# A change to a kernel

A Trainium2 kernel in raw Bass for eight cores. Each change is traced through the code before it is run; then its result is given, and at the end why.

## The inputs

From the reference program:

~~~python
kernel_name = 'mk_seq_preln_d1_jaxref_1024_600205'
def setup_inputs(seed: int = 0):
    np.random.seed(seed)
    _w = jnp.asarray
    def _L0_attn_setup():
        import jax, jax.numpy as jnp
        import numpy as np
        MAX_DISTANCE = 10
        BIAS_SCALE = 0.01
        def distance_bias(seq_len, dtype):
            pos = jnp.arange(seq_len, dtype=dtype)
            d = jnp.abs(pos[None, :] - pos[:, None])
            return jnp.clip(d, 0, MAX_DISTANCE) * BIAS_SCALE
        key = jax.random.key(seed)
        k1, k2 = jax.random.split(key)
        B, S, D_IN, D_OUT = (4, 2048, 1024, 1024)
        x = jax.random.normal(k1, (B, S, D_IN), dtype=jnp.float32)
        W = jax.random.normal(k2, (D_OUT, D_IN), dtype=jnp.float32) * (1.0 / np.sqrt(D_IN))
        b = jnp.zeros((D_OUT,), dtype=jnp.float32)
        return {'x': x, 'W': W, 'b': b}
    _L0_attn_in = _L0_attn_setup()
    def _L0_ffn_setup():
        import jax, jax.numpy as jnp
        import numpy as np
        EPS = 1e-05
        @jax.custom_vjp
        def ste_quantize(w):
            scale = jnp.maximum(jnp.mean(jnp.abs(w)), EPS)
            return jnp.clip(jnp.round(w / scale), -1.0, 1.0)
        def _ste_fwd(w):
            return (ste_quantize(w), None)
        def _ste_bwd(_, g):
            return (g,)
        ste_quantize.defvjp(_ste_fwd, _ste_bwd)
        key = jax.random.key(seed)
        k1, k2 = jax.random.split(key)
        x = jax.random.normal(k1, (8, 8192, 1024), dtype=jnp.float32)
        weight = jax.random.normal(k2, (1024, 1024), dtype=jnp.float32) * 0.02
        return {'x': x, 'weight': weight}
    _L0_ffn_in = _L0_ffn_setup()
    _d = {
        "L0_attn_x": _L0_attn_in["x"],
        "L0_attn_W": _L0_attn_in["W"],
        "L0_attn_b": _L0_attn_in["b"],
        "L0_ffn_weight": _L0_ffn_in["weight"],
    }
    _x0 = _d["L0_attn_x"]
    _d["L0_attn_x"] = jax.random.normal(jax.random.fold_in(jax.random.key(seed), 1), (8, 4096, 1024), dtype=_x0.dtype)
    del _x0
    return _d
~~~

## The kernel

This version passes the check below. Parts that the changes do not touch are left out, as marked.

~~~python
import contextlib
import numpy as np
import concourse.bass as bass
import concourse.mybir as mybir
from concourse.bass_utils import run_bass_kernel_spmd
F32 = mybir.dt.float32
BF16 = mybir.dt.bfloat16
AF = mybir.ActivationFunctionType
ALU = mybir.AluOpType
AXX = mybir.AxisListType.X
P = 128
D = 1024
NH = D // P
S = 4096
NST = S // P
NCH = S // 512
EPS = 1e-5
MAXD = 10
BSCALE = 0.01
BWID = P + MAXD - 1
EPITCH = S + P
KiB = 1024
ARENA = 16512
ARENA_END = 229344
class Queue:
    def __init__(self, name, sem, chained):
        self.name = name
        self.sem = sem
        self.chained = chained
        self.n = 0
        self.ops = []
    def op(self, fn, *waits):
        self.n += 1
        self.ops.append((fn, waits, (self.sem, self.n), 1, None))
        return (self.sem, self.n)
    def dma(self, slot, fn, *waits):
        slot.v += 16
        self.ops.append((fn, waits, (slot.sem, slot.v), 16, None))
        return (slot.sem, slot.v)
    def last(self):
        return (self.sem, self.n)
    def emit(self, eng):
        seen = {}
        done = 0
        def wait(tok):
            sem, v = tok
            if v <= 0 or seen.get(sem.name, 0) >= v:
                return
            seen[sem.name] = v
            eng.wait_ge(sem, v)
        for fn, waits, post, amt, _ in self.ops:
            for tok in waits:
                if tok is not None:
                    wait(tok)
            if self.chained and amt == 1 and done:
                wait((self.sem, done))
            inst = fn(eng, wait)
            inst.then_inc(post[0], amt)
            if amt == 1:
                done = post[1]
class Slot:
    def __init__(self, sem):
        self.sem = sem
        self.v = 0
def build_nc():
    nc = bass.Bass("TRN2", target_bir_lowering=False,
                   detect_race_conditions=False)
    x_d = nc.dram_tensor("x", [S, D], F32, kind="ExternalInput").ap()
    wt_d = nc.dram_tensor("wt", [D, D], F32, kind="ExternalInput").ap()
    b_d = nc.dram_tensor("b", [D], F32, kind="ExternalInput").ap()
    ft_d = nc.dram_tensor("ft", [D, D], F32, kind="ExternalInput").ap()
    out_d = nc.dram_tensor("out", [S, D], F32, kind="ExternalOutput").ap()
    es_d = nc.dram_tensor("escr", [S, EPITCH], F32, kind="Internal").ap()
    with contextlib.ExitStack() as ctx:
        bank = [ctx.enter_context(nc.psum_tensor(f"pb{i}", [P, 512], F32))
                for i in range(6)]
        tbank = [ctx.enter_context(nc.psum_tensor(f"pt{i}", [P, 1024], BF16))
                 for i in range(2)]
        nviews = [0]
        def at(off, cols, dt, tag):
            nviews[0] += 1
            h = nc.alloc_sbuf_tensor_at(f"{tag}_{nviews[0]}", [P, cols], dt,
                                        offset=ARENA + off)
            size = cols * (4 if dt == F32 else 2)
            assert ARENA + off + size <= ARENA_END, (tag, off, size)
            return h[:, :]
        R_FT = 0
        R_F = 64 * KiB
        R_WT = 128 * KiB
        R_CM = 144 * KiB
        R_LN = 160 * KiB
        R_ER = 176 * KiB
        R_XB = 184 * KiB
        R_PT0 = 196 * KiB
        R_MISC = 204 * KiB
        fT = at(R_FT, NH * S, BF16, "fT")
        f_sb = at(R_F, NST * D, BF16, "f")
        wst = [at(R_F + (16 + 2 * i) * 2 * KiB, NH * P, F32, f"wst{i}")
               for i in range(NH)]
        WT = at(R_WT, NH * D, BF16, "WT")
        cmax = at(R_CM, S, F32, "cmax")
        lnb = [at(R_LN + i * 2 * KiB, D, BF16, f"lnb{i}") for i in range(2)]
        ln1T = at(R_LN + 4 * KiB, NH * 512, BF16, "ln1T")
        NER = 4
        ering = [at(R_ER + i * 2 * KiB, 512, F32, f"er{i}")
                 for i in range(NER)]
        xb = [at(R_XB + i * 4 * KiB, D, F32, f"xb{i}") for i in range(3)]
        xb.append(at(R_LN + 12 * KiB, D, F32, "xb3"))
        xe = [at(R_F + (16 + 4 * i) * KiB, D, F32, f"xe{i}")
              for i in range(4)]
        p31 = at(R_F + 28 * 2 * KiB, S, BF16, "p31")
        wqT = at(R_FT + 16 * KiB, NH * D, BF16, "wqT")
        eB = [at(R_LN, S, F32, "eB0"), at(R_WT, S, F32, "eB1"),
              at(R_FT, S, F32, "eB2")]
        p_sb = at(R_FT + 32 * KiB, S, BF16, "p")
        pT = [at(R_FT + 40 * KiB, S, BF16, "pTa"),
              at(R_PT0, S, BF16, "pTb")]
        xres = [at(R_FT + (48 + 4 * i) * KiB, D, F32, f"xres{i}")
                for i in range(2)]
        outb = at(R_FT + 56 * KiB, D, F32, "outb")
        ln2 = at(R_FT + 60 * KiB, D, BF16, "ln2")
        ln2T = at(R_FT + 62 * KiB, D, BF16, "ln2T")
        out1 = [at(R_ER + i * 4 * KiB, D, F32, f"o1{i}") for i in range(2)]
        acc = at(R_XB + 4 * KiB, 16 * P, F32, "acc")
        mo = [R_MISC]
        def misc(cols, dt, tag):
            o = (mo[0] + 31) // 32 * 32
            mo[0] = o + cols * (4 if dt == F32 else 2)
            return at(o, cols, dt, tag)
        idb = misc(P, BF16, "idb")
        idf = misc(P, F32, "idf")
        band = misc(BWID, F32, "band")
        tmp = misc(P, F32, "tmp")
# ... lines 134 to 138 left out
        def col(c, n=1):
            return st[:, c:c + n]
        BST, MV, STD, RSTD = 0, 24, 28, 30
        EPSC, ZERO, ONE2 = 32, 33, 34
        SCALE, HTH, NHTH, TOT = 36, 37, 38, 39
        RL, ABS8, ROWB, L31 = 40, 44, 52, 56
        def mksem(name):
            return ctx.enter_context(nc.semaphore(name))
        PE = Queue("tensor", mksem("pe"), False)
        DVE = Queue("vector", mksem("dve"), True)
        ACT = Queue("scalar", mksem("act"), True)
        POOL = Queue("gpsimd", mksem("pool"), True)
        SP = Queue("sync", mksem("sp"), False)
        sl_x = [Slot(mksem(f"dx{i}")) for i in range(8)]
        sl_w = [Slot(mksem(f"dw{i}")) for i in range(NH)]
        sl_b = Slot(mksem("db"))
        sl_e = [Slot(mksem(f"de{i}")) for i in range(NER)]
        sl_ekeep = [Slot(mksem(f"df{i}")) for i in range(16)]
        sl_row = [Slot(mksem(f"dr{i}")) for i in range(3)]
        sl_col = [Slot(mksem(f"dc{i}")) for i in range(3)]
        sl_res = [Slot(mksem(f"ds{i}")) for i in range(2)]
        sl_o = Slot(mksem("do"))
        POOL.op(lambda e, w: e.iota(
            tmp[:, :], [[1, P]], channel_multiplier=0,
            allow_small_or_imprecise_dtypes=True))
        POOL.op(lambda e, w: e.iota(
            band[:, :], [[1, BWID]], channel_multiplier=0,
            allow_small_or_imprecise_dtypes=True))
        t_iota = POOL.op(lambda e, w: e.iota(
            col(ROWB), [[1, 1]], base=0, channel_multiplier=1,
            allow_small_or_imprecise_dtypes=True))
        t_b = POOL.dma(sl_b, lambda e, w: e.dma_start(
            b_sb[:, :], b_d.rearrange("(c p) -> p c", p=P),
            allow_slow_non_contiguous=True))
# ... lines 173 to 181 left out
        def emit_band():
            DVE.op(lambda e, w: e.tensor_scalar(
                band[:, :], band[:, :], col(ROWB), -float(MAXD - 1),
                ALU.subtract, ALU.add))
            DVE.op(lambda e, w: e.tensor_scalar(
                fband2[:, :], band[:, :], -1.0, float(MAXD),
                ALU.mult, ALU.add))
            DVE.op(lambda e, w: e.tensor_scalar_add(
                band[:, :], band[:, :], float(MAXD)))
            DVE.op(lambda e, w: e.tensor_tensor(
                band[:, :], band[:, :], fband2[:, :], ALU.min))
            return DVE.op(lambda e, w: e.tensor_scalar(
                band[:, :], band[:, :], 0.0, -BSCALE, ALU.max, ALU.mult))
        fband2 = at(R_ER, BWID, F32, "band2")
        def warm(n):
            def t_warm(e, w):
                inst = None
                for _ in range(n):
                    inst = e.matmul(bank[0][:, 0:P], idf[:, :], idf[:, :],
                                    start=True, stop=True)
                return inst
            PE.op(t_warm, t_idf)
        warm(20)
        tfree = [None, None]
        tcount = [0]
        def tpack(srcs, waits, evac_q, dst, dst3, evac_waits):
            i = tcount[0] % 2
            tcount[0] += 1
            tb = tbank[i]
            def pe(e, w):
                inst = None
                for k, s_ in enumerate(srcs):
                    inst = e.transpose(tb[:, k * P:(k + 1) * P], s_, idb[:, :])
                return inst
            tp = PE.op(pe, tfree[i], t_idb, *waits)
            src = tb[:, 0:len(srcs) * P]
            if dst3:
                src = src.rearrange("p (c x) -> p c x", c=len(srcs))
            if evac_q is DVE:
                ev = DVE.op(lambda e, w: e.tensor_copy(dst, src), tp,
                            *evac_waits)
            else:
                ev = ACT.op(lambda e, w: e.copy(dst, src), tp, *evac_waits)
            tfree[i] = ev
            return tp, ev
        x_tok = {}
        apply_tok = {}
        xtr_tok = {}
        ln1T_tok = {}
        rstd_tok = {}
        fproj_pe = {}
        def xbuf(s):
            return xe[s - 4] if 4 <= s < 8 else xb[s % 4]
        def x_load(s):
            w = apply_tok.get(s - 8 if s < 12 else s - 4)
            k = s if s < 8 else s % 4
            x_tok[s] = SP.dma(sl_x[k], lambda e, w_: e.dma_start(
                xbuf(s)[:, :], x_d[s * P:(s + 1) * P, :]), w)
        def ln_moments(src, k, *waits):
            b0 = BST + 12 * k
            DVE.op(lambda e, w: e.bn_stats(col(b0, 6), src[:, 0:512]), *waits)
            DVE.op(lambda e, w: e.bn_stats(col(b0 + 6, 6), src[:, 512:1024]))
            return DVE.op(lambda e, w: e.bn_aggr(col(MV + 2 * k, 2),
                                                 col(b0, 12)))
        def ln_rstd(k, t):
            ACT.op(lambda e, w: e.activation(
                col(STD + k), col(MV + 2 * k + 1), AF.Ln, bias=col(EPSC),
                scale=1.0), t, t_const)
            return ACT.op(lambda e, w: e.activation(
                col(RSTD + k), col(STD + k), AF.Exp, bias=col(ZERO),
                scale=-0.5))
        def ln_stats(s):
            rstd_tok[s] = ln_rstd(s % 2, ln_moments(xbuf(s), s % 2, x_tok[s]))
        def ln_apply(s):
            k = s % 2
            apply_tok[s] = DVE.op(lambda e, w: e.tensor_scalar(
                lnb[k][:, :], xbuf(s)[:, :], col(MV + 2 * k),
                col(RSTD + k), ALU.subtract, ALU.mult),
                rstd_tok[s], xtr_tok.get(s - 2))
            if s < 4:
                x_load(s + 8)
            elif 8 <= s < NST - 4:
                x_load(s + 4)
        def xtrans(s, q=None):
            k, pos = s % 2, s % 4
            dst = ln1T.rearrange("p (c x) -> p c x", c=NH)[
                :, :, pos * P:(pos + 1) * P]
            srcs = [lnb[k][:, j * P:(j + 1) * P] for j in range(NH)]
            xtr_tok[s], ln1T_tok[s] = tpack(
                srcs, [apply_tok[s]], q or ACT, dst, True,
                [fproj_pe.get(s // 4 - 1)])
        cast_tok = {}
        fT_tok = {}
        fbank_free = [None, None]
        def w_load(h):
            sl_w[h].tok = SP.dma(sl_w[h], lambda e, w: e.dma_start(
                wst[h].rearrange("p (c x) -> p c x", c=NH),
                wt_d[:, h * P:(h + 1) * P].rearrange("(c p) x -> p c x", p=P)))
        def w_cast(h):
            cast_tok[h] = POOL.op(lambda e, w: e.tensor_copy(
                WT[:, h * D:(h + 1) * D], wst[h][:, :]), sl_w[h].tok)
        def fproj(c, h):
            bk = bank[4 + h % 2]
            def pe(e, w):
                inst = None
                for dc in range(NH):
                    inst = e.matmul(
                        bk[:, :], WT[:, h * D + dc * P:h * D + (dc + 1) * P],
                        ln1T[:, dc * 512:(dc + 1) * 512],
                        start=(dc == 0), stop=(dc == NH - 1))
                return inst
            tp = PE.op(pe, fbank_free[h % 2], cast_tok[h],
                       *[ln1T_tok[4 * c + i] for i in range(4)])
            fproj_pe[c] = tp
            base = h * S + c * 512
            fT_tok[(c, h)] = fbank_free[h % 2] = ACT.op(
                lambda e, w: e.activation(
                    fT[:, base:base + 512], bk[:, :], AF.Identity,
                    bias=b_sb[:, h:h + 1], scale=1.0), tp, t_b)
        f_tok = {}
        ftr_pe = {}
        def ftrans(s, *waits):
            srcs = [fT[:, h * S + s * P:h * S + (s + 1) * P]
                    for h in range(NH)]
            ftr_pe[s], f_tok[s] = tpack(srcs, [fT_tok[(s // 4, NH - 1)]], ACT,
                                f_sb[:, s * D:(s + 1) * D], False,
                                list(waits))
        ecount = [0]
        ebank_free = [None] * 4
        er_count = [0]
        er_free = [(None, None)] * NER
        store_toks = {}
        nq_of = {}
        e_last_dve = {}
        e_last_pe = [None]
        def egroup(I, q):
# ... lines 318 to 323 left out
            bk = bank[i]
            def pe(e, w):
                inst = None
                for h in range(NH):
                    w(fT_tok[(I // 4, h)])
                    inst = e.matmul(
                        bk[:, 0:n], fT[:, h * S + I * P:h * S + (I + 1) * P],
                        fT[:, h * S + c0:h * S + c0 + n],
                        start=(h == 0), stop=(h == NH - 1))
                return inst
# ... lines 334 to 367 left out
        def nq(I):
            return (I + 4) // 4
        MB, MC = bank[4], bank[5]
        negm_tok = {}
        mb_tok = {}
        mb_free = [None]
        mc_free = [None]
        def mfin_col(I, *waits):
            q = nq_of[I]
            k = q + (1 if I < NST - 1 else 0)
            if I < NST - 1:
                t = PE.op(lambda e, w: e.transpose(
                    MC[:, 0:P], cmax[:, I * P:(I + 1) * P], idf[:, :]),
                    mc_free[0], *waits)
                mc_free[0] = DVE.op(lambda e, w: e.reduce_max(
                    rm[:, I * 9 + q:I * 9 + q + 1], MC[:, 0:P], AXX), t)
            negm_tok[I] = DVE.op(lambda e, w: e.reduce_max(
                negm[:, I:I + 1], rm[:, I * 9:I * 9 + k], AXX, negate=True))
        tmp_free = [None]
        tmp_tok = {}
        def mfin_tmp(I):
            tmp_tok[I] = DVE.op(lambda e, w: e.tensor_scalar(
                tmp[:, :], idf[:, :], 0.0, negm[:, I:I + 1], ALU.mult,
                ALU.add), tmp_free[0])
        def mfin_row(I):
            t = tmp_tok[I]
            mb_tok[I] = tmp_free[0] = PE.op(lambda e, w: e.transpose(
                MB[:, 0:P], tmp[:, :], idf[:, :]), t, mb_free[0])
# ... lines 396 to 403 left out
        def eslot(I):
            return (NST - 1 - I) % 3
        def loadE(I):
            k = eslot(I)
            if I == NST - 3:
                free = [e_last_pe[0]]
            elif I == NST - 4:
                free = [exp_tok[NST - 1], sub_tok[NST - 2]] + store_toks[
                    NST - 1]
            elif I == NST - 5:
                free = [exp_tok[I + 3], expc_tok[I + 3]] + store_toks[NST - 2]
            else:
                free = [exp_tok[I + 3], expc_tok[I + 3]]
            n = (I + 1) * P
            stored = store_toks[I] if I >= NST - 4 else []
            row_tok[I] = SP.dma(sl_row[k], lambda e, w: e.dma_start(
                eB[k][:, 0:n], es_d[I * P:(I + 1) * P, 0:n]),
                *free, *stored)
            below = []
            if I >= NST - 5:
                for J in range(I + 1, NST):
                    below += store_toks[J]
            col_tok[I] = SP.dma(sl_col[k], lambda e, w: e.dma_start(
                eB[k][:, n:S].rearrange("p (j x) -> p j x", x=P),
                es_d[(I + 1) * P:S, I * P:(I + 1) * P].rearrange(
                    "(j p) x -> p j x", p=P)), *free, *below)
        def sub(I):
            n = NST - 1 - I
            dst = eB[eslot(I)][:, (I + 1) * P:S]
            src = dst
            if I == NST - 2:
                src = eB[0][:, I * P:(I + 1) * P]
            dst = dst.rearrange("p (j x) -> p j x", x=P)
            src = src.rearrange("p (j x) -> p j x", x=P)
            mbv = MB[:, 0:P].unsqueeze(1).broadcast_to([P, n, P])
            sub_tok[I] = mb_free[0] = DVE.op(lambda e, w: e.tensor_tensor(
                dst, src, mbv, ALU.add), col_tok.get(I), mb_tok[I])
        def prow(I):
            return p31 if I == NST - 1 else p_sb
        def exp_row(I):
            n = (I + 1) * P
            src = eB[eslot(I)][:, 0:n]
            exp_tok[I] = ACT.op(lambda e, w: e.activation(
                p_sb[:, 0:n], src, AF.Exp, bias=negm[:, I:I + 1],
                scale=1.0, accum_out=lrow[:, I:I + 1]),
                negm_tok[I], row_tok.get(I), ptr_pe.get(I + 1),
                e_last_pe[0])
        def exp_row31(g):
            c = slice(g * D, (g + 1) * D)
            exp_tok[NST - 1] = exp_tok[(NST - 1, g)] = ACT.op(
                lambda e, w: e.activation(
                    p31[:, c], eB[0][:, c], AF.Exp,
                    bias=negm[:, NST - 1:NST], scale=1.0,
                    accum_out=col(L31 + g)), negm_tok[NST - 1])
        def exp_col(I):
            if I == NST - 1:
                return
            n = (I + 1) * P
            k = eslot(I)
            expc_tok[I] = ACT.op(lambda e, w: e.activation(
                pT[I % 2][:, n:S], eB[k][:, n:S], AF.Exp, bias=col(ZERO),
                scale=1.0), sub_tok[I], av_pe.get(I + 2), e_last_pe[0])
        def npack(I):
            return (I + 8) // 8
# ... lines 468 to 505 left out
        def lmm(I):
            if I == NST - 1:
                return
            l_pe[I] = acc_free[0] = PE.op(lambda e, w: e.matmul(
                MC[:, 256:258], acc[:, 0:P], col(ONE2, 2), start=True,
                stop=True), csum_tok[I], mc_free[0])
        def rl(I):
            k = RL + I % 2
            if I == NST - 1:
                DVE.op(lambda e, w: e.reduce_sum(
                    col(k), col(L31, 4), AXX), exp_tok[I])
                rl_tok[I] = DVE.op(lambda e, w: e.reciprocal(col(k), col(k)))
                return
            mc_free[0] = DVE.op(lambda e, w: e.tensor_tensor(
                col(k), MC[:, 256:257], lrow[:, I:I + 1], ALU.add),
                l_pe[I], exp_tok[I])
            rl_tok[I] = DVE.op(lambda e, w: e.reciprocal(col(k), col(k)))
        out1_tok = {}
        res_tok = {}
        def res_load(I):
            free = [out1_tok.get((I + 2, 1)), e_last_pe[0]]
            res_tok[I] = SP.dma(sl_res[I % 2], lambda e, w: e.dma_start(
                xres[I % 2][:, :], x_d[I * P:(I + 1) * P, :]), *free)
        def av(I, nb, j0, j1):
            order = list(range(I + 1, NST)) + list(range(0, I + 1))
            def pe(e, w):
                inst = None
                for pos in range(j0, j1):
                    j = order[pos]
                    if j > I:
                        w(expc_tok[I])
                    else:
                        w(pT_tok[(I, j // 8)])
                    w(f_tok[j])
                    inst = e.matmul(
                        bank[nb][:, :], pT[I % 2][:, j * P:(j + 1) * P],
                        f_sb[:, j * D + nb * 512:j * D + (nb + 1) * 512],
                        start=(pos == 0), stop=(pos == NST - 1))
                return inst
            waits = []
            if j0 == 0:
                waits = [out1_tok.get((I + 1, nb)), ebank_free[nb]]
            av_pe[I] = PE.op(pe, *waits)
        def out1_half(I, nb):
            s0 = nb * 512
            out1_tok[(I, nb)] = DVE.op(lambda e, w: e.scalar_tensor_tensor(
                out1[I % 2][:, s0:s0 + 512], bank[nb][:, :],
                col(RL + I % 2), xres[I % 2][:, s0:s0 + 512],
                ALU.mult, ALU.add), av_pe[I], res_tok[I], rl_tok[I],
                *[t for r in er_free for t in r])
        ln2_rstd = {}
        ln2_tok = {}
        ln2T_pe = {}
        ln2T_tok = {}
        ffn_pe = {}
        fin_tok = {}
        o_tok = {}
        ln2_mom = {}
        def ln2_moments(I):
            ln2_mom[I] = ln_moments(out1[I % 2], I % 2)
        def ln2_apply(I):
            k = I % 2
            ln2_rstd[I] = ln_rstd(k, ln2_mom[I])
            ln2_tok[I] = DVE.op(lambda e, w: e.tensor_scalar(
                ln2[:, :], out1[k][:, :], col(MV + 2 * k), col(RSTD + k),
                ALU.subtract, ALU.mult), ln2_rstd[I], ln2T_pe.get(I + 1))
        def ln2_trans(I):
            srcs = [ln2[:, j * P:(j + 1) * P] for j in range(NH)]
            ln2T_pe[I], ln2T_tok[I] = tpack(
                srcs, [ln2_tok[I]], ACT, ln2T[:, :], False,
                [ffn_pe.get(I + 1)])
        wq_tok = [None]
        def ffn(I):
            for nb in range(2):
                bk = bank[2 + nb]
                def pe(e, w, nb=nb, bk=bk):
                    inst = None
                    for c in range(NH):
                        inst = e.matmul(
                            bk[:, :], ln2T[:, c * P:(c + 1) * P],
                            wqT[:, c * D + nb * 512:c * D + (nb + 1) * 512],
                            start=(c == 0), stop=(c == NH - 1))
                    return inst
                ffn_pe[I] = PE.op(pe, ln2T_tok[I], wq_tok[0],
                                  ebank_free[2 + nb], fin_tok.get((I + 1, nb)))
                ffn_pe[(I, nb)] = ffn_pe[I]
        def final(I):
            for nb in range(2):
                s0 = nb * 512
                fin_tok[(I, nb)] = DVE.op(
                    lambda e, w, s0=s0, nb=nb: e.scalar_tensor_tensor(
                        outb[:, s0:s0 + 512], bank[2 + nb][:, :], col(SCALE),
                        out1[I % 2][:, s0:s0 + 512], ALU.mult, ALU.add),
                    ffn_pe[(I, nb)], o_tok.get(I + 1))
            o_tok[I] = SP.dma(sl_o, lambda e, w: e.dma_start(
                out_d[I * P:(I + 1) * P, :], outb[:, :]), fin_tok[(I, 1)])
        def ft_load(i, c, free):
            return SP.dma(sl_x[i], lambda e, w: e.dma_start(
                xb[i][:, :], ft_d[c * P:(c + 1) * P, :]), free)
        ab_tok = {}
        ft_tok = {}
        def absum_load(c):
            free = ab_tok.get(c - 3) or apply_tok[NST - 4 + c % 3]
            ft_tok[c] = ft_load(c % 3, c, free)
        def absum(c):
            i = c % 3
            ab_tok[c] = ACT.op(lambda e, w: e.activation(
                xb[i][:, :], xb[i][:, :], AF.Abs, bias=col(ZERO), scale=1.0,
                accum_out=col(ABS8 + c)), ft_tok[c])
        def scale_prep():
            DVE.op(lambda e, w: e.reduce_sum(col(TOT), col(ABS8, 8), AXX),
                   ab_tok[7])
            t = DVE.op(lambda e, w: e.tensor_scalar(
                tmp[:, :], idf[:, :], 0.0, col(TOT), ALU.mult, ALU.add))
            tp = PE.op(lambda e, w: e.matmul(
                MB[:, 0:2], tmp[:, :], col(ONE2, 2), start=True, stop=True),
                t, fbank_free[0])
            tmp_free[0] = tp
            mb_free[0] = DVE.op(lambda e, w: e.tensor_scalar(
                col(SCALE), MB[:, 0:1], 1.0 / (D * D), EPS, ALU.mult,
                ALU.max), tp)
            DVE.op(lambda e, w: e.tensor_scalar_mul(
                col(HTH), col(SCALE), 0.5))
            return DVE.op(lambda e, w: e.tensor_scalar_mul(
                col(NHTH), col(SCALE), -0.5))
        q_tok = {}
        def quant_load(c):
            i = 2 * (c % 2)
            free = q_tok.get(c - 2) or ab_tok[6 if i == 0 else 5]
            ft_tok[8 + c] = ft_load(i, c, free)
        def quant(c):
            i = 2 * (c % 2)
            dst = wqT[:, c * D:(c + 1) * D]
            DVE.op(lambda e, w: e.tensor_scalar(
                dst, xb[i][:, :], col(NHTH), None, ALU.is_lt),
                ft_tok[8 + c], e_last_pe[0])
            q_tok[c] = DVE.op(lambda e, w: e.scalar_tensor_tensor(
                dst, xb[i][:, :], col(HTH), dst, ALU.is_gt, ALU.subtract))
            wq_tok[0] = q_tok[c]
            if c + 2 < NH:
                quant_load(c + 2)
        for s in range(4):
            x_load(s)
        for h in range(NH):
            w_load(h)
        for s in range(4, 8):
            x_load(s)
        for h in range(NH):
            w_cast(h)
        ln_stats(0)
        ln_stats(1)
        ln_apply(0)
        xtrans(0)
        warm(8)
        ln_apply(1)
        ln_stats(2)
        xtrans(1)
        warm(8)
        ln_apply(2)
        ln_stats(3)
        xtrans(2)
        warm(8)
        ln_apply(3)
        xtrans(3)
        emit_band()
        for c in range(NCH):
            nxt = 4 * (c + 1)
            more = c + 1 < NCH
            for h in range(NH):
                fproj(c, h)
                if more:
                    if h == 1:
                        ln_stats(nxt)
                    if h == 3:
                        ln_stats(nxt + 1)
                    if h == 4:
                        ln_apply(nxt)
                    if h == 6:
                        ln_apply(nxt + 1)
                        ln_stats(nxt + 2)
                elif h in (2, 4, 6):
                    absum(h // 2 - 1)
                    absum_load(h // 2 + 2)
            if more:
                groups = [(I, q) for I in range(4 * c, 4 * c + 4)
                          for q in range(nq(I))]
                def x2():
                    ln_apply(nxt + 2)
                    ln_stats(nxt + 3)
                packs = [
                    lambda: xtrans(nxt),
                    lambda: (xtrans(nxt + 1), x2()),
                    lambda: ftrans(4 * c),
                    lambda: (xtrans(nxt + 2), ln_apply(nxt + 3)),
                    lambda: ftrans(4 * c + 1),
                    lambda: xtrans(nxt + 3),
                    lambda: ftrans(4 * c + 2),
                    lambda: ftrans(4 * c + 3),
                ]
                done = 0
                for i, (I, q) in enumerate(groups):
                    egroup(I, q)
                    want = (i + 1) * len(packs) // len(groups)
                    while done < want:
                        packs[done]()
                        done += 1
                if c == NCH - 2:
                    for i in range(3):
                        absum_load(i)
            else:
                todo = {}
                def when(i, fn):
                    todo.setdefault(i, []).append(fn)
                groups = [(I, q) for I in (31, 30, 29, 28)
                          for q in range(nq(I))]
                for k in range(3, 8):
                    when(2 * k - 6, lambda k=k: absum(k))
                    if k + 3 < 8:
                        when(2 * k - 6, lambda k=k: absum_load(k + 3))
                when(10, scale_prep)
                when(11, lambda: (quant_load(0), quant_load(1)))
                when(9, lambda: mfin_col(31))
                for g in range(4):
                    when(9 + 3 * g, lambda g=g: exp_row31(g))
                    when(13 + 3 * g, lambda g=g: ptrans(
                        31, g, ACT if g % 2 else DVE))
                for k in range(4):
                    when(25 + 2 * k, lambda k=k: ftrans(28 + k, ptr_pe[31]))
                when(18, lambda: (mfin_col(30, e_last_dve[30]), mfin_tmp(30)))
                when(20, lambda: mfin_row(30))
                when(20, lambda: sub(30))
                for i, (I, q) in enumerate(groups):
                    egroup(I, q)
                    for fn in todo.pop(i, []):
                        fn()
                assert not todo
        e_last_pe[0] = ftr_pe[NST - 1]
        res_load(31)
        loadE(29)
        loadE(28)
        rl(31)
        exp_col(30)
        exp_row(30)
        last_cm = e_last_dve[28]
        for I in range(NST - 1, -1, -1):
            nx, nn, pv = I - 1, I - 2, I + 1
            first = I == NST - 1
            if not first:
                if nx >= 0:
                    exp_col(nx)
                ln2_moments(pv)
            if nn >= 0:
                mfin_col(nn, last_cm)
                mfin_tmp(nn)
            if nx >= 0:
                res_load(nx)
            if not first and I - 3 >= 0:
                loadE(I - 3)
            marks = {}
            def at_mark(nb, pos, fn):
                marks.setdefault((nb, pos), []).append(fn)
            if nx >= 0:
# ... lines 768 to 770 left out
                for g in range(npack(nx)):
                    at_mark(*places[g], lambda g=g: ptrans(nx, g, ACT))
            if not first:
                at_mark(0, 18, lambda: ln2_apply(pv))
                at_mark(0, 26, lambda: (lmm(I), rl(I)))
                at_mark(1, 8, lambda: ln2_trans(pv))
            if nx >= 0:
                at_mark(0, 26, lambda: csum(nx))
            if nn >= 0:
                at_mark(0, 28, lambda: mfin_row(nn))
                at_mark(1, 2, lambda: sub(nn))
                at_mark(1, 21 if first else 14, lambda: exp_row(nn))
            if first:
                for i, m in enumerate([(0, 2), (0, 16), (0, 30), (1, 14)]):
                    at_mark(*m, lambda i=i: quant(i))
            if I == NST - 2:
                for i, m in enumerate([(0, 22), (1, 4), (1, 12), (1, 16)]):
                    at_mark(*m, lambda i=i: quant(4 + i))
            for nb in range(2):
                cut = sorted({0, 32} | {p for (n_, p) in marks if n_ == nb})
                for a, b in zip(cut, cut[1:]):
                    for fn in marks.get((nb, a), []):
                        fn()
                    av(I, nb, a, b)
                out1_half(I, nb)
            if not first:
                ffn(pv)
                final(pv)
        ln2_moments(0)
        ln2_apply(0)
        ln2_trans(0)
        ffn(0)
        final(0)
        with nc.Block() as block:
            @block.tensor
            def _(eng):
                PE.emit(eng)
            @block.vector
            def _(eng):
                DVE.emit(eng)
            @block.scalar
            def _(eng):
                ACT.emit(eng)
            @block.sync
            def _(eng):
                SP.emit(eng)
                eng.wait_ge(sl_o.sem, sl_o.v)
            @block.gpsimd
            def _(eng):
                POOL.emit(eng)
    return nc
_NC_CACHE = {}
def get_nc():
    if S not in _NC_CACHE:
        _NC_CACHE[S] = build_nc()
    return _NC_CACHE[S]
def kernel(L0_attn_x, L0_attn_W, L0_attn_b, L0_ffn_weight):
    x = np.ascontiguousarray(np.asarray(L0_attn_x))
    W = np.asarray(L0_attn_W)
    b = np.ascontiguousarray(np.asarray(L0_attn_b))
    wf = np.asarray(L0_ffn_weight)
    wt = np.ascontiguousarray(W.T)
    ft = np.ascontiguousarray(wf.T)
    B, S_, Dm = x.shape
    assert Dm == D and B == 8 and S_ == S
    nc = get_nc()
    in_maps = [{"x": x[c], "wt": wt, "b": b, "ft": ft} for c in range(B)]
    res = run_bass_kernel_spmd(nc, in_maps, core_ids=list(range(B)))
    return np.stack([np.asarray(r["out"]) for r in res.results], axis=0)
~~~

## The check

Each version is built for the chip and then run in the instruction-level simulator with its race detector on. The run must end, and the outputs must be finite and agree with the reference within bounds. A version can fail by a data race, a semaphore race, a deadlock, NaN or inf, wrong values, a read of memory that it has not written, or a refusal by the build. The simulator fills memory that was never written with NaN and refuses most reads of bytes that still belong to an earlier tile.

## Change 1, to the kernel above

~~~diff
--- before.py
+++ after.py
@@ -66,10 +66,11 @@
     nc = bass.Bass("TRN2", target_bir_lowering=False,
                    detect_race_conditions=False)
     x_d = nc.dram_tensor("x", [S, D], F32, kind="ExternalInput").ap()
-    wt_d = nc.dram_tensor("wt", [D, D], F32, kind="ExternalInput").ap()
+    wt_d = nc.dram_tensor("wt", [NH, P, D], F32, kind="ExternalInput").ap()
     b_d = nc.dram_tensor("b", [D], F32, kind="ExternalInput").ap()
     ft_d = nc.dram_tensor("ft", [D, D], F32, kind="ExternalInput").ap()
     out_d = nc.dram_tensor("out", [S, D], F32, kind="ExternalOutput").ap()
+    wq_d = nc.dram_tensor("wqscr", [D, D], BF16, kind="Internal").ap()
     es_d = nc.dram_tensor("escr", [S, EPITCH], F32, kind="Internal").ap()
     with contextlib.ExitStack() as ctx:
         bank = [ctx.enter_context(nc.psum_tensor(f"pb{i}", [P, 512], F32))
@@ -100,7 +101,8 @@
         WT = at(R_WT, NH * D, BF16, "WT")
         cmax = at(R_CM, S, F32, "cmax")
         lnb = [at(R_LN + i * 2 * KiB, D, BF16, f"lnb{i}") for i in range(2)]
-        ln1T = at(R_LN + 4 * KiB, NH * 512, BF16, "ln1T")
+        ln1T = [at(R_PT0, NH * 512, BF16, "ln1Ta"),
+                at(R_LN + 4 * KiB, NH * 512, BF16, "ln1Tb")]
         NER = 4
         ering = [at(R_ER + i * 2 * KiB, 512, F32, f"er{i}")
                  for i in range(NER)]
@@ -108,6 +110,10 @@
         xb.append(at(R_LN + 12 * KiB, D, F32, "xb3"))
         xe = [at(R_F + (16 + 4 * i) * KiB, D, F32, f"xe{i}")
               for i in range(4)]
+        absj = at(R_F + 12 * 2 * KiB, D, BF16, "absj")
+        wqb_strip = [14, 15] + [12 + 2 * c for c in range(2, NH)]
+        wqb = [at(R_F + wqb_strip[c] * 2 * KiB, D, BF16, f"wqb{c}")
+               for c in range(NH)]
         p31 = at(R_F + 28 * 2 * KiB, S, BF16, "p31")
         wqT = at(R_FT + 16 * KiB, NH * D, BF16, "wqT")
         eB = [at(R_LN, S, F32, "eB0"), at(R_WT, S, F32, "eB1"),
@@ -120,6 +126,7 @@
         outb = at(R_FT + 56 * KiB, D, F32, "outb")
         ln2 = at(R_FT + 60 * KiB, D, BF16, "ln2")
         ln2T = at(R_FT + 62 * KiB, D, BF16, "ln2T")
+        ln2T0 = at(R_FT + 32 * KiB, D, BF16, "ln2T0")
         out1 = [at(R_ER + i * 4 * KiB, D, F32, f"o1{i}") for i in range(2)]
         acc = at(R_XB + 4 * KiB, 16 * P, F32, "acc")
         mo = [R_MISC]
@@ -158,6 +165,7 @@
         sl_col = [Slot(mksem(f"dc{i}")) for i in range(3)]
         sl_res = [Slot(mksem(f"ds{i}")) for i in range(2)]
         sl_o = Slot(mksem("do"))
+        sl_o2 = [Slot(mksem(f"dp{i}")) for i in range(2)]
         POOL.op(lambda e, w: e.iota(
             tmp[:, :], [[1, P]], channel_multiplier=0,
             allow_small_or_imprecise_dtypes=True))
@@ -244,6 +252,10 @@
             return DVE.op(lambda e, w: e.bn_aggr(col(MV + 2 * k, 2),
                                                  col(b0, 12)))
         def ln_rstd(k, t):
+            return POOL.op(lambda e, w: e.tensor_scalar(
+                col(RSTD + k), col(MV + 2 * k + 1), EPS, -0.5, ALU.add,
+                ALU.pow), t)
+        def ln_rstd_act(k, t):
             ACT.op(lambda e, w: e.activation(
                 col(STD + k), col(MV + 2 * k + 1), AF.Ln, bias=col(EPSC),
                 scale=1.0), t, t_const)
@@ -251,7 +263,8 @@
                 col(RSTD + k), col(STD + k), AF.Exp, bias=col(ZERO),
                 scale=-0.5))
         def ln_stats(s):
-            rstd_tok[s] = ln_rstd(s % 2, ln_moments(xbuf(s), s % 2, x_tok[s]))
+            t = ln_moments(xbuf(s), s % 2, x_tok[s])
+            rstd_tok[s] = (ln_rstd_act if s < 4 else ln_rstd)(s % 2, t)
         def ln_apply(s):
             k = s % 2
             apply_tok[s] = DVE.op(lambda e, w: e.tensor_scalar(
@@ -264,19 +277,18 @@
                 x_load(s + 4)
         def xtrans(s, q=None):
             k, pos = s % 2, s % 4
-            dst = ln1T.rearrange("p (c x) -> p c x", c=NH)[
+            dst = ln1T[s // 4 % 2].rearrange("p (c x) -> p c x", c=NH)[
                 :, :, pos * P:(pos + 1) * P]
             srcs = [lnb[k][:, j * P:(j + 1) * P] for j in range(NH)]
             xtr_tok[s], ln1T_tok[s] = tpack(
                 srcs, [apply_tok[s]], q or ACT, dst, True,
-                [fproj_pe.get(s // 4 - 1)])
+                [fproj_pe.get(s // 4 - 2)])
         cast_tok = {}
         fT_tok = {}
         fbank_free = [None, None]
         def w_load(h):
             sl_w[h].tok = SP.dma(sl_w[h], lambda e, w: e.dma_start(
-                wst[h].rearrange("p (c x) -> p c x", c=NH),
-                wt_d[:, h * P:(h + 1) * P].rearrange("(c p) x -> p c x", p=P)))
+                wst[h][:, :], wt_d[h]))
         def w_cast(h):
             cast_tok[h] = POOL.op(lambda e, w: e.tensor_copy(
                 WT[:, h * D:(h + 1) * D], wst[h][:, :]), sl_w[h].tok)
@@ -287,7 +299,7 @@
                 for dc in range(NH):
                     inst = e.matmul(
                         bk[:, :], WT[:, h * D + dc * P:h * D + (dc + 1) * P],
-                        ln1T[:, dc * 512:(dc + 1) * 512],
+                        ln1T[c % 2][:, dc * 512:(dc + 1) * 512],
                         start=(dc == 0), stop=(dc == NH - 1))
                 return inst
             tp = PE.op(pe, fbank_free[h % 2], cast_tok[h],
@@ -301,6 +313,13 @@
         f_tok = {}
         ftr_pe = {}
         def ftrans(s, *waits):
+            waits = list(waits)
+            if s == 12:
+                waits.append(ab_tok[NH - 1])
+            if s >= 16:
+                waits.append(q_tok[(s - 16) // 2])
+            if s in wqb_strip:
+                waits.append(wqst_tok[wqb_strip.index(s)])
             srcs = [fT[:, h * S + s * P:h * S + (s + 1) * P]
                     for h in range(NH)]
             ftr_pe[s], f_tok[s] = tpack(srcs, [fT_tok[(s // 4, NH - 1)]], ACT,
@@ -560,12 +579,10 @@
         ffn_pe = {}
         fin_tok = {}
         o_tok = {}
-        ln2_mom = {}
         def ln2_moments(I):
-            ln2_mom[I] = ln_moments(out1[I % 2], I % 2)
+            ln2_rstd[I] = ln_rstd(I % 2, ln_moments(out1[I % 2], I % 2))
         def ln2_apply(I):
             k = I % 2
-            ln2_rstd[I] = ln_rstd(k, ln2_mom[I])
             ln2_tok[I] = DVE.op(lambda e, w: e.tensor_scalar(
                 ln2[:, :], out1[k][:, :], col(MV + 2 * k), col(RSTD + k),
                 ALU.subtract, ALU.mult), ln2_rstd[I], ln2T_pe.get(I + 1))
@@ -599,51 +616,85 @@
                     ffn_pe[(I, nb)], o_tok.get(I + 1))
             o_tok[I] = SP.dma(sl_o, lambda e, w: e.dma_start(
                 out_d[I * P:(I + 1) * P, :], outb[:, :]), fin_tok[(I, 1)])
-        def ft_load(i, c, free):
-            return SP.dma(sl_x[i], lambda e, w: e.dma_start(
-                xb[i][:, :], ft_d[c * P:(c + 1) * P, :]), free)
+        def ln2_stats0(nb):
+            src = out1[0][:, nb * 512:(nb + 1) * 512]
+            DVE.op(lambda e, w: e.bn_stats(col(BST + 6 * nb, 6), src))
+        def tail():
+            t = ln_rstd(0, DVE.op(lambda e, w: e.bn_aggr(
+                col(MV, 2), col(BST, 12))))
+            at_ = []
+            for nb in range(2):
+                cs = slice(nb * 512, nb * 512 + 512)
+                at_.append(DVE.op(lambda e, w, cs=cs: e.tensor_scalar(
+                    ln2[:, cs], out1[0][:, cs], col(MV), col(RSTD),
+                    ALU.subtract, ALU.mult), t, ln2T_pe[1]))
+            ev = []
+            for nb in range(2):
+                srcs = [ln2[:, j * P:(j + 1) * P]
+                        for j in range(4 * nb, 4 * nb + 4)]
+                _, t = tpack(srcs, [at_[nb]], DVE if nb else ACT,
+                             ln2T0[:, nb * 512:(nb + 1) * 512], False, [])
+                ev.append(t)
+            final(1)
+            for nb in range(2):
+                def pe(e, w, nb=nb):
+                    inst = None
+                    for c in range(NH):
+                        w(ev[c // 4])
+                        inst = e.matmul(
+                            bank[4 + nb][:, :], ln2T0[:, c * P:(c + 1) * P],
+                            wqT[:, c * D + nb * 512:c * D + (nb + 1) * 512],
+                            start=(c == 0), stop=(c == NH - 1))
+                    return inst
+                tp = PE.op(pe, mb_free[0], mc_free[0])
+                cs = slice(nb * 512, nb * 512 + 512)
+                t = DVE.op(lambda e, w, cs=cs, nb=nb: e.scalar_tensor_tensor(
+                    xres[1][:, cs], bank[4 + nb][:, :], col(SCALE),
+                    out1[0][:, cs], ALU.mult, ALU.add), tp)
+                SP.dma(sl_o2[nb], lambda e, w, cs=cs: e.dma_start(
+                    out_d[0:P, cs], xres[1][:, cs]), t)
+        ft_tok = {}
         ab_tok = {}
-        ft_tok = {}
-        def absum_load(c):
-            free = ab_tok.get(c - 3) or apply_tok[NST - 4 + c % 3]
-            ft_tok[c] = ft_load(c % 3, c, free)
+        q_tok = {}
+        wqst_tok = {}
+        def ft_load(c):
+            ft_tok[c] = SP.dma(sl_w[c], lambda e, w: e.dma_start(
+                wst[c][:, :], ft_d[c * P:(c + 1) * P, :]), cast_tok[c])
         def absum(c):
-            i = c % 3
             ab_tok[c] = ACT.op(lambda e, w: e.activation(
-                xb[i][:, :], xb[i][:, :], AF.Abs, bias=col(ZERO), scale=1.0,
-                accum_out=col(ABS8 + c)), ft_tok[c])
+                absj[:, :], wst[c][:, :], AF.Abs, bias=col(ZERO), scale=1.0,
+                accum_out=col(ABS8 + c)), ft_tok[c], apply_tok[7])
         def scale_prep():
             DVE.op(lambda e, w: e.reduce_sum(col(TOT), col(ABS8, 8), AXX),
                    ab_tok[7])
             t = DVE.op(lambda e, w: e.tensor_scalar(
                 tmp[:, :], idf[:, :], 0.0, col(TOT), ALU.mult, ALU.add))
             tp = PE.op(lambda e, w: e.matmul(
-                MB[:, 0:2], tmp[:, :], col(ONE2, 2), start=True, stop=True),
-                t, fbank_free[0])
+                bank[4][:, 0:2], tmp[:, :], col(ONE2, 2), start=True,
+                stop=True), t, fbank_free[0])
             tmp_free[0] = tp
-            mb_free[0] = DVE.op(lambda e, w: e.tensor_scalar(
-                col(SCALE), MB[:, 0:1], 1.0 / (D * D), EPS, ALU.mult,
+            fbank_free[0] = DVE.op(lambda e, w: e.tensor_scalar(
+                col(SCALE), bank[4][:, 0:1], 1.0 / (D * D), EPS, ALU.mult,
                 ALU.max), tp)
             DVE.op(lambda e, w: e.tensor_scalar_mul(
                 col(HTH), col(SCALE), 0.5))
             return DVE.op(lambda e, w: e.tensor_scalar_mul(
                 col(NHTH), col(SCALE), -0.5))
-        q_tok = {}
-        def quant_load(c):
-            i = 2 * (c % 2)
-            free = q_tok.get(c - 2) or ab_tok[6 if i == 0 else 5]
-            ft_tok[8 + c] = ft_load(i, c, free)
         def quant(c):
-            i = 2 * (c % 2)
-            dst = wqT[:, c * D:(c + 1) * D]
+            dst = wqb[c]
             DVE.op(lambda e, w: e.tensor_scalar(
-                dst, xb[i][:, :], col(NHTH), None, ALU.is_lt),
-                ft_tok[8 + c], e_last_pe[0])
+                dst[:, :], wst[c][:, :], col(NHTH), None, ALU.is_lt),
+                ft_tok[c])
             q_tok[c] = DVE.op(lambda e, w: e.scalar_tensor_tensor(
-                dst, xb[i][:, :], col(HTH), dst, ALU.is_gt, ALU.subtract))
-            wq_tok[0] = q_tok[c]
-            if c + 2 < NH:
-                quant_load(c + 2)
+                dst[:, :], wst[c][:, :], col(HTH), dst[:, :], ALU.is_gt,
+                ALU.subtract))
+            wqst_tok[c] = SP.dma(sl_w[c], lambda e, w: e.dma_start(
+                wq_d[c * P:(c + 1) * P, :], dst[:, :]), q_tok[c])
+        def wq_load():
+            wq_tok[0] = SP.dma(sl_w[0], lambda e, w: e.dma_start(
+                wqT.rearrange("p (c x) -> p c x", c=NH),
+                wq_d.rearrange("(c p) x -> p c x", p=P)),
+                e_last_pe[0], *[wqst_tok[c] for c in range(NH)])
         for s in range(4):
             x_load(s)
         for h in range(NH):
@@ -652,28 +703,21 @@
             x_load(s)
         for h in range(NH):
             w_cast(h)
-        ln_stats(0)
-        ln_stats(1)
-        ln_apply(0)
-        xtrans(0)
-        warm(8)
-        ln_apply(1)
-        ln_stats(2)
-        xtrans(1)
-        warm(8)
-        ln_apply(2)
-        ln_stats(3)
-        xtrans(2)
-        warm(8)
+        for k in range(4):
+            ln_stats(k)
+            if k:
+                ln_apply(k - 1)
+                xtrans(k - 1)
+                warm(9)
         ln_apply(3)
-        xtrans(3)
+        xtrans(3, DVE)
         emit_band()
         for c in range(NCH):
             nxt = 4 * (c + 1)
             more = c + 1 < NCH
             for h in range(NH):
                 fproj(c, h)
-                if more:
+                if more and c:
                     if h == 1:
                         ln_stats(nxt)
                     if h == 3:
@@ -683,9 +727,18 @@
                     if h == 6:
                         ln_apply(nxt + 1)
                         ln_stats(nxt + 2)
-                elif h in (2, 4, 6):
-                    absum(h // 2 - 1)
-                    absum_load(h // 2 + 2)
+                if c == 1:
+                    ft_load(h)
+                if c == 2 and h % 2:
+                    absum(h // 2)
+                if c in (4, 5, 6) and h == 7:
+                    quant(c * 2 - 6 if c < 6 else 7)
+            if c == 0:
+                ln_stats(nxt)
+                ln_stats(nxt + 1)
+                ln_apply(nxt)
+                ln_apply(nxt + 1)
+                ln_stats(nxt + 2)
             if more:
                 groups = [(I, q) for I in range(4 * c, 4 * c + 4)
                           for q in range(nq(I))]
@@ -702,28 +755,32 @@
                     lambda: ftrans(4 * c + 2),
                     lambda: ftrans(4 * c + 3),
                 ]
+                extra = {}
+                if c == 2:
+                    extra = {2 + 3 * k: lambda k=k: absum(4 + k)
+                             for k in range(4)}
+                if c == 3:
+                    extra = {1: scale_prep, 4: lambda: quant(0),
+                             8: lambda: quant(1)}
+                if c == 4:
+                    extra = {5: lambda: quant(3)}
+                if c == 5:
+                    extra = {5: lambda: quant(5), 16: lambda: quant(6)}
                 done = 0
                 for i, (I, q) in enumerate(groups):
                     egroup(I, q)
+                    if i in extra:
+                        extra[i]()
                     want = (i + 1) * len(packs) // len(groups)
                     while done < want:
                         packs[done]()
                         done += 1
-                if c == NCH - 2:
-                    for i in range(3):
-                        absum_load(i)
             else:
                 todo = {}
                 def when(i, fn):
                     todo.setdefault(i, []).append(fn)
                 groups = [(I, q) for I in (31, 30, 29, 28)
                           for q in range(nq(I))]
-                for k in range(3, 8):
-                    when(2 * k - 6, lambda k=k: absum(k))
-                    if k + 3 < 8:
-                        when(2 * k - 6, lambda k=k: absum_load(k + 3))
-                when(10, scale_prep)
-                when(11, lambda: (quant_load(0), quant_load(1)))
                 when(9, lambda: mfin_col(31))
                 for g in range(4):
                     when(9 + 3 * g, lambda g=g: exp_row31(g))
@@ -742,6 +799,7 @@
         e_last_pe[0] = ftr_pe[NST - 1]
         res_load(31)
         loadE(29)
+        wq_load()
         loadE(28)
         rl(31)
         exp_col(30)
@@ -754,7 +812,7 @@
                 if nx >= 0:
                     exp_col(nx)
                 ln2_moments(pv)
-            if nn >= 0:
+            if nn >= 0 and not first:
                 mfin_col(nn, last_cm)
                 mfin_tmp(nn)
             if nx >= 0:
@@ -777,15 +835,12 @@
             if nx >= 0:
                 at_mark(0, 26, lambda: csum(nx))
             if nn >= 0:
+                if first:
+                    at_mark(0, 16, lambda: (mfin_col(nn, last_cm),
+                                            mfin_tmp(nn)))
                 at_mark(0, 28, lambda: mfin_row(nn))
-                at_mark(1, 2, lambda: sub(nn))
+                at_mark(1, 24 if first else 2, lambda: sub(nn))
                 at_mark(1, 21 if first else 14, lambda: exp_row(nn))
-            if first:
-                for i, m in enumerate([(0, 2), (0, 16), (0, 30), (1, 14)]):
-                    at_mark(*m, lambda i=i: quant(i))
-            if I == NST - 2:
-                for i, m in enumerate([(0, 22), (1, 4), (1, 12), (1, 16)]):
-                    at_mark(*m, lambda i=i: quant(4 + i))
             for nb in range(2):
                 cut = sorted({0, 32} | {p for (n_, p) in marks if n_ == nb})
                 for a, b in zip(cut, cut[1:]):
@@ -793,14 +848,13 @@
                         fn()
                     av(I, nb, a, b)
                 out1_half(I, nb)
+                if I == 0:
+                    ln2_stats0(nb)
             if not first:
                 ffn(pv)
-                final(pv)
-        ln2_moments(0)
-        ln2_apply(0)
-        ln2_trans(0)
-        ffn(0)
-        final(0)
+                if I:
+                    final(pv)
+        tail()
         with nc.Block() as block:
             @block.tensor
             def _(eng):
@@ -815,6 +869,8 @@
             def _(eng):
                 SP.emit(eng)
                 eng.wait_ge(sl_o.sem, sl_o.v)
+                for sl in sl_o2:
+                    eng.wait_ge(sl.sem, sl.v)
             @block.gpsimd
             def _(eng):
                 POOL.emit(eng)
@@ -829,7 +885,8 @@
     W = np.asarray(L0_attn_W)
     b = np.ascontiguousarray(np.asarray(L0_attn_b))
     wf = np.asarray(L0_ffn_weight)
-    wt = np.ascontiguousarray(W.T)
+    wt = np.ascontiguousarray(
+        W.T.reshape(NH, P, NH, P).transpose(2, 1, 0, 3).reshape(NH, P, D))
     ft = np.ascontiguousarray(wf.T)
     B, S_, Dm = x.shape
     assert Dm == D and B == 8 and S_ == S
~~~

### Trace

1. The hunks, in order.
- `wt_d` becomes [NH, P, D]; `wq_d` is a new BF16 DRAM scratch.
- `ln1T` becomes two buffers (R_PT0, R_LN+4K). New views: `absj` (R_F+24K), `wqb` (2 KiB strips of R_F), `ln2T0` (R_FT+32K, over `p_sb`).
- New semaphores `dp0`, `dp1`.
- `ln_rstd` moves to POOL with `pow`; `ln_rstd_act` stays for s<4.
- `xtrans`, `fproj`: parity buffers. `w_load`: contiguous. `ftrans`: new waits.
- `ln2_moments` takes over the rstd; `tail()` replaces the last row.
- `ft_load`, `absum`, `quant`, `wq_load` use `wst`, `wqb`, `wq_d`. `scale_prep` uses bank[4] and `fbank_free[0]`.
- Schedule moves; final waits; host layout of `wt`.

2. Weight layout. Old: wst[h][p, c*128+x] = W.T[c*128+p, h*128+x]. New host array: reshape axes (c,p,h,x), transpose(2,1,0,3) gives (h,p,c,x), so [h,p,c*128+x]. The values are identical, and `wt_d[h]` is [128,1024].

3. `ln1T[0]` at R_PT0 occupies 196 to 204 KiB, 8 KiB (8*512*2). `pT[1]` is pTb on the same bytes, first written by `ptrans(31)` or exp_col(31) (which returns). Chunk 7 uses c%2=1, so `ln1T[0]` is last read by fproj(6,7). ptrans(31, 0) comes at group 13 of c=7; its PE transposes follow fproj(7), and the evacuation waits on that transpose. The Trainium skill says matmuls complete in program order, so the old reads are finished. xb[0..2] end at 196 KiB. `ln1T[1]` is at 164 to 172 KiB, as before; eB0 (160 to 176) takes it later. eB0 is filled by egroup for row 31, partly left out; the chunk parity for 7 keeps the old address, so that protection is unchanged.

4. Reuse of `ln1T`: xtrans(s) waits fproj_pe[s//4-2]. For s=8 (buffer 0) the key is 0, whose last value is fproj(0,7). fproj_pe[c] is overwritten for each h, ending at h=7, and xtrans(8) is called in the pack phase of c=1, after that. This closes.

5. `wst` geometry: wst[i] is at R_F+(32+4i)K, i.e. strips 16+2i and 17+2i. `xe[i]` is at R_F+16K+4i K, strips 8..15. `absj` is strip 12, inside xe[2] (24..28K). absum waits apply_tok[7]; DVE is chained, so applies 4..7 are complete. `wqb_strip` = [14,15,16,18,20,22,24,26]. wqb[0], wqb[1] lie in xe[3] (28..32K), read by apply(7), long before quant(0) in c=3.

6. Does wqb[2] (strip 16) overwrite live `wst`? wst[0] is strips 16,17, consumed by quant(0). quant(2) is at c=4, h=7, later on chained DVE. wqb[3] strip 18 is wst[1]; wqb[4] strip 20 is wst[2]; wqb[5] 22 is wst[3]; wqb[6] 24 is wst[4]; wqb[7] 26 is wst[5]. Each source is consumed earlier on DVE, and by absum earlier still through ab_tok[7] in scale_prep. wst[6], wst[7] are strips 28..31; p31 is at strip 28 to 31 and is written by exp_row31 in c=7. quant(6) at c=5 and quant(7) at c=6, h=7 must precede it: exp_row31(0) at group 9 waits negm_tok[31], a DVE op after quant(7). Closed.

7. `ftrans` against these. ftrans(12) is in c=3's packs, s==12 waits ab_tok[7]; ACT is chained anyway. ftrans(14), ftrans(15) need wqst_tok[0], [1]: both must exist when called. c=3 groups: rows 12..15 with nq=(I+4)//4 = 4 each, except nq(12)=4, nq(15)=4, so 16 groups. Packs: 8 over 16, pack k at i=2k+1. quant(0) at i=4, quant(1) at i=8; ftrans(12) is pack 2 at i=5, ftrans(13) pack 4 at i=9, ftrans(14) pack 6 at i=13. Tokens exist.

8. c=4, rows 16..19, nq=5: 20 groups. quant(2) at h=7, quant(3) at i=5. pack 2 needs (i+1)*8//20>=3, i=7: ftrans(16) needs q_tok[0] and wqst_tok[2], present. ftrans(17): q_tok[0]. ftrans(18) at pack 6: q_tok[1], wqst_tok[3]. c=5, 24 groups: quant(4) at h=7, quant(5) at i=5, quant(6) at i=16. ftrans(20): pack 2 done at i=8, needs q_tok[2], wqst_tok[4]; ftrans(22) at pack 6, i=20, needs q_tok[3], wqst_tok[5]. c=6: ftrans(24) q_tok[4], wqst_tok[6]; ftrans(26) q_tok[5], wqst_tok[7]. c=7: ftrans(28..31) q_tok[6], q_tok[7]. No KeyError.

9. Slot semaphores `sl_w[c]`: w_load posts 16, ft_load 32 after cast_tok[c] (cast waited 16), wqst 48 after q_tok (quant waited 32), wq_load on sl_w[0] 64 after waiting wqst 48. Every increment is ordered. `sl_o2` has one increment each.
SP order: wqst waits sit among x_loads; could SP deadlock? wqst(2) waits quant(2), whose inputs are issued earlier. scale_prep's PE matmul waits ab_tok[7] through DVE. absum(7) on ACT is at c=2, i=11 of 12 groups (rows 8..11, nq=3); index 2+9=11 exists. No cycle.

10. `scale_prep` in c=3 at i=1: bank[4] was last read by evacuation fproj(3,6), fbank_free[0]; the next fproj(4,0) waits the new fbank_free[0]. `tmp`: read by t_idf setup early; lines left out. bank[4] is also MB: mb_free stays None for mfin_row(30) on PE at c=7, group 20. It writes MB while fproj(7,6)'s ACT evacuation may be unread? Formerly mb_free[0] was set after scale_prep, which waited fbank_free[0]. Now: mfin_row(30) waits tmp_tok[30], a DVE op after mfin_col(31), (30). negm[30] needs egroup rows of q up to chunk 7, whose matmuls `w(fT_tok[(I // 4, h)])` for h=0..7 of chunk 7. fT_tok[(7,6)] and (7,7) are the evacuations themselves, waited on PE before mfin_row. MC: `I < NST-1` transposes likewise follow on PE. Closed.

11. POOL rstd: reads MV, writes RSTD in SBUF `st`. RSTD's previous reader is ln_apply(s-2) on DVE, earlier than bn_aggr on chained DVE, whose token POOL waits. MV is rewritten only after apply of the same parity. ACT/POOL parity: ln_rstd_act(2) precedes the apply(2) that bn_aggr(4) follows. Initial loop: stats(0); stats(1), apply(0); stats(2), apply(1); fine, two parities. The Trainium skill lists no GpSimd `pow` rule; variance plus 1e-5 to -0.5 is finite. POOL's w_casts sit ahead of stats(4), without a cycle: wst loads precede them on SP.

12. Chunk 0 moved stats(4): x_load(4..7) exists. ln_apply(4) writes lnb[0], waiting xtr_tok[2]; present. ln_apply(4) does not load further; apply(8) does x_load(12). Slots: s=8..11 use xb[s%4], waiting apply(s-8), on sl_x[0..3]. The packs of c=0: 4 groups. ftrans(0) needs fT. Fine.

13. LN2: ln2_moments(pv) now writes RSTD on POOL before quants; ln2_apply waits it. Parity pv%2; prior apply of pv+2 is earlier on DVE. `wq_load` writes wqT (R_FT+16..32K) after ftr_pe[31], the last fT reader on PE; egroup reads precede in PE order. eB2 (R_FT..16K) and p_sb do not overlap. ffn waits wq_tok[0]; tail's matmul has no such wait but PE already waited in ffn. wq_d's layout: row c*128+p equals ft row, matching the old wqT.

14. The first-iteration move: mfin_col(29) at (0,16), sub(29) at (1,24) after exp_row(29) at (1,21). mfin_row(29) at (0,28) still follows its tmp. The marks at (0,26) csum(30) and (0,2..) ptrans are partly left out. mfin_col's MC transpose waits mc_free. exp_col(29) in the next iteration comes after sub(29).

15. Tail. At I=0: no final(1) inside; ffn(1) issued, final(1) in tail after tpack. out1[1] is untouched. ln2_stats0(nb) writes BST 0..5, 6..11; parity 0. MV/RSTD parity 0 last used by ln2_apply(2), in iteration I=1. ln2 write waits ln2T_pe[1]. ln2T0 over p_sb: p_sb's last readers are ptrans(0) PE transposes, earlier in PE order than tail's transposes, which the evacuations wait on. bank[4], [5]: waits mb_free (sub(0)), mc_free (rl(0)). xres[1] is read by out1_half(1,*), on DVE earlier; res_load(1) done. `tail`'s apply writes ln2 once `t` holds the pow token; loop comprehension `t` is bound: inside `at_`, `t` is evaluated at the call. The PE closure's `ev` is complete. `_, t` rebinding is harmless.

16. The riskiest access is quant's wqb strip over consumed wst, closed by chained DVE and ftrans's `q_tok`/`wqst_tok` waits. Next is bank[4] as MB without mb_free, closed by `w(fT_tok[(I // 4, h)])`. No fault was found in the printed lines; residual risk lies in POOL `pow` and the hidden lines. The forecast is a pass.

Verdict before the run: it passes the check (chance of passing: 77 in 100).

### Result

The version was refused by the build.

~~~text
AssertionError: tensor_scalar on nc.gpsimd: op0=add and op1=pow must each be one of bypass, add, subtract, mult, max, min, is_equal, is_gt, is_ge, is_le, is_lt, the Pool engine's TENSOR_SCALAR op set (neuron-cc: NCC_IXCG966 "Instruction engine check failed (Pool)"; a bit-vector op pair is a Vector-engine-only form there, NCC_IBIR766). not_equal and the bit-vector ops run on nc.vector.tensor_scalar; divide, pow, mod and abs_max on neither engine's tensor_scalar
  line 874, in build_nc: @block.gpsimd
  line 876, in _: POOL.emit(eng)
  line 57, in emit: inst = fn(eng, wait)
  line 255, in <lambda>: return POOL.op(lambda e, w: e.tensor_scalar(
~~~

## Trying a fix

The message refuses `tensor_scalar` on `nc.gpsimd` because `op1=pow` is outside the Pool engine's set; `op0=add` is in it. The path is `POOL.emit`, `fn(eng, wait)` and the lambda at line 255, in the new `ln_rstd` of change 1. Step 11 checked its ordering and finite value, not the operation's legality. The message says that neither engine's `tensor_scalar` has `pow`, so moving the line to DVE would fail too. The repair must supply (variance + EPS)^-0.5 by a legal route. `ln_rstd_act` already does so with `AF.Ln` and `AF.Exp` on ACT, and serves s<4. One function should serve the other LN1 rows, `ln2_moments` and `tail` as well. No other printed line uses `pow`; the other printed POOL operations are `iota` and `tensor_copy`.

~~~diff
--- before.py
+++ after.py
@@ -253,8 +253,4 @@
                                                  col(b0, 12)))
         def ln_rstd(k, t):
-            return POOL.op(lambda e, w: e.tensor_scalar(
-                col(RSTD + k), col(MV + 2 * k + 1), EPS, -0.5, ALU.add,
-                ALU.pow), t)
-        def ln_rstd_act(k, t):
             ACT.op(lambda e, w: e.activation(
                 col(STD + k), col(MV + 2 * k + 1), AF.Ln, bias=col(EPSC),
@@ -265,5 +261,5 @@
         def ln_stats(s):
             t = ln_moments(xbuf(s), s % 2, x_tok[s])
-            rstd_tok[s] = (ln_rstd_act if s < 4 else ln_rstd)(s % 2, t)
+            rstd_tok[s] = ln_rstd(s % 2, t)
         def ln_apply(s):
             k = s % 2
~~~

No `pow` is left, and both activations already pass in the kernel before the change. The risk is ACT's order: `ln2_moments` now queues them before the row's later evacuations. Their token names a DVE operation already queued, which depends only on earlier work, so no cycle forms. `STD` stays on chained ACT, and `RSTD`'s old reader precedes `bn_aggr` on chained DVE. No semaphore or SBUF is added. The refusal could still hide a fault in the rescheduled or left-out lines. Chance of passing: 85 in 100.

The patched version passed the check.

The run confirms that the Pool instruction was the fault and that no second fault the check can see lay behind it, though the patched version was not run on a chip. The patch cures it: no `pow` is issued. It gives up taking the root off ACT for LN1 rows 4 to 31 and for every LN2 row. The calls in `ln2_moments` and `tail` keep the change's places; the rest of change 1 stands. One sentence of the try is incomplete: besides `iota` and `tensor_copy`, the printed POOL queue also issues the `dma_start` of `b_d`, which the patch does not touch.

## Why change 1 failed

The rule that decides is the engine's accepted set of operations for `tensor_scalar`, and it comes from the build's refusal. No order of events and no semaphore value enters. Before the change, the root was taken on ACT by `AF.Ln` and `AF.Exp`, so the question did not arise. A queue entry is only a lambda until `emit` calls it, so the refusal comes after all tokens are laid out.

On a chip. The build refuses this version, so no program exists and nothing reaches a chip.

The trace in hindsight. Step 11 went wrong. It took "variance plus 1e-5 to -0.5 is finite", and having met no rule against `pow`, as proof that the new operation is legal on Pool. Step 16 did name "POOL `pow`" as residual risk, yet still forecast a pass.

The printed code gave a warning. Before the change no printed line uses `ALU.pow`; the printed `tensor_scalar` calls use subtract, add, mult, max and `is_lt`. The change itself kept the ACT pair for rows below 4. A new operation on a new engine needed positive support.

Step 13 has a smaller error: it says `ln2_moments(pv)` writes RSTD "before quants". The change moves all `quant` calls into chunks 3 to 6, ahead of every `ln2_moments`. Its conclusion on parity does not depend on that. The groups, strips and slot values recounted in steps 5 to 9 hold, and the patched version passed with them unchanged.

To carry over. When a change moves arithmetic to Pool's `tensor_scalar`, check each of its two ALU operations against that engine's accepted set; by the message `pow` is in neither Pool's nor Vector's set, and finite arithmetic does not make an operation legal.
